# A change to a kernel

A Trainium2 kernel in Tile. Each change is traced through the code before it is run; then its result is given, and at the end why.

## The inputs

From the reference program:

~~~python
kernel_name = 'mk_gnn_resnorm_d1_gnn_r8_220b8f'
_drawn_inputs = setup_inputs
def setup_inputs(seed: int=0):
    np.random.seed(seed)
    _w = jnp.asarray
    def _rec_inputs():
        import jax
        import jax.numpy as jnp
        _gk = jax.random.key(seed)
        x = -0.0005121 + 1.001 * jax.random.normal(jax.random.fold_in(_gk, 1), (6250, 64), jnp.float32)
        _s = jax.random.randint(jax.random.fold_in(_gk, 2), (100000,), 0, 6250, jnp.int32)
        _d = jax.random.randint(jax.random.fold_in(_gk, 3), (100000,), 0, 6250, jnp.int32)
        _loop = jnp.arange(6250, dtype=jnp.int32)
        src = jnp.concatenate([_s, _d, _loop])
        dst = jnp.concatenate([_d, _s, _loop])
        _o = jnp.argsort(dst, stable=True)
        src = src[_o]
        dst = dst[_o]
        edge_attr_64 = -8.16379e-05 + 0.999858 * jax.random.normal(jax.random.fold_in(_gk, 11), (206250, 64), jnp.float32)
        return (x, src, dst, edge_attr_64)
    x, src, dst, edge_attr_64 = _rec_inputs()
    def _L0_gnn_setup():
        import jax, jax.numpy as jnp
        import numpy as np
        N = 6250
        EG = 200000
        IN = 64
        OUT = 64
        H = 4
        D = OUT // H
        key = jax.random.key(seed)
        ks = jax.random.split(key, 12)
        s = 1.0 / np.sqrt(IN)
        return {'x': jax.random.normal(ks[0], (N, IN), jnp.float32), 'edge_attr': jax.random.normal(ks[1], (EG, IN), jnp.float32), 'edge_index': jax.random.randint(ks[2], (2, EG), 0, N, jnp.int32), 'Wq': jax.random.uniform(ks[3], (OUT, IN), jnp.float32, -s, s), 'bq': jax.random.uniform(ks[4], (OUT,), jnp.float32, -s, s), 'Wk': jax.random.uniform(ks[5], (OUT, IN), jnp.float32, -s, s), 'bk': jax.random.uniform(ks[6], (OUT,), jnp.float32, -s, s), 'We': jax.random.uniform(ks[7], (OUT, IN), jnp.float32, -s, s), 'be': jax.random.uniform(ks[8], (OUT,), jnp.float32, -s, s), 'Wv': jax.random.uniform(ks[9], (OUT, IN), jnp.float32, -s, s), 'bv': jax.random.uniform(ks[10], (OUT,), jnp.float32, -s, s)}
    _L0_gnn_all = _L0_gnn_setup()
    _L0_gnn_in = {k: v for k, v in _L0_gnn_all.items() if k in ('Wq', 'bq', 'Wk', 'bk', 'We', 'be', 'Wv', 'bv')}
    del _L0_gnn_all
    return {'x': x, 'src': src, 'dst': dst, 'edge_attr_64': edge_attr_64, 'L0_gnn_Wq': _L0_gnn_in['Wq'], 'L0_gnn_bq': _L0_gnn_in['bq'], 'L0_gnn_Wk': _L0_gnn_in['Wk'], 'L0_gnn_bk': _L0_gnn_in['bk'], 'L0_gnn_We': _L0_gnn_in['We'], 'L0_gnn_be': _L0_gnn_in['be'], 'L0_gnn_Wv': _L0_gnn_in['Wv'], 'L0_gnn_bv': _L0_gnn_in['bv']}
def setup_inputs(seed=0):
    import zlib
    import numpy as np
    out = dict(_drawn_inputs(seed))
    spreads = {}
    factors = {'L0_gnn_bq': 2.919}
    for name, (base, spread) in spreads.items():
        noise = np.random.default_rng([zlib.crc32(name.encode()), seed]).standard_normal(out[name].shape)
        drawn = base * np.exp(spread * noise) if base else spread * noise
        out[name] = jnp.asarray(drawn.astype(out[name].dtype))
    for name, factor in factors.items():
        out[name] = (out[name] * factor).astype(out[name].dtype)
    return out
~~~

## The kernel

This version passes the check below. Parts that the changes do not touch are left out, as marked.

~~~python
from contextlib import ExitStack
import concourse.bass as bass
import concourse.tile as tile
from concourse import mybir
from concourse._compat import with_exitstack
F32 = mybir.dt.float32
BF16 = mybir.dt.bfloat16
I32 = mybir.dt.int32
AF = mybir.ActivationFunctionType
OP = mybir.AluOpType
AX = mybir.AxisListType
P = 128
N = 6250
C = 64
H = 4
D = C // H
E = 206250
T = -(-E // P)
G = 8
NG = -(-T // G)
STEPS = [(g, 2) for g in range(0, NG - 8, 2)] + [(g, 1) for g in range(NG - 8, NG)]
NS = len(STEPS)
NR2 = 112
ONES = NS - 8
WHOLE = NS - 2
LG = 2
RG = 16
NB = 50
NR = P * NB
RING = 8
STEP = 31
SLACK = 27
BATCHES = 16, 32, 47
KEYS = 26 * 8
W = 42
CB = 10
KVB = 5
XG = 4
TB = 4
PAD = N
SPARE = N + 1
TABLES = 4
BIG = N // P
REST = N - BIG * P
def tiles_of(g):
    return min(G, T - g * G)
def tiles_in(s):
    return sum(tiles_of(g) for g in groups_of(s))
def groups_of(s):
    return range(STEPS[s][0], STEPS[s][0] + STEPS[s][1])
BATCH = 4
UNITS = NB // 2
MOST = 4
def first_unit(g):
    return 15 * (g // 2) + 7 * (g % 2)
def when(k):
    return max(g for g in range(2 * k // 15 + 2) if first_unit(g) <= k)
LAST = max(m for m in range(1, NG) if when(UNITS * m - 1) + 6 < NG)
BEGIN = [when(UNITS * m) for m in range(LAST)]
READY = [when(UNITS * m + UNITS - 1) for m in range(LAST)]
PICKED = [(READY[m] + 4, READY[m] + 6) for m in range(LAST)]
ALL_PICKED = {g for pair in PICKED for g in pair}
assert len(ALL_PICKED) == 2 * LAST and min(ALL_PICKED) > 6
assert all(BEGIN[m + 1] > BEGIN[m] + 2 for m in range(LAST - 1))
def place_of(g):
    s = max(s for s in range(NS) if STEPS[s][0] <= g)
    return s, (g - STEPS[s][0]) * G
def is_picked(g, j):
    return g in ALL_PICKED and j >= tiles_of(g) - 2
def about_where(g):
    return STEP * g + g // 32
def layer_norm(nc, pool, acc, p, b):
    mean = pool.tile([P, b], F32, name="mean")[:p]
# ... lines 74 to 76 left out
    sq = pool.tile([P, b, C], F32, name="sq")[:p]
    nc.scalar.activation(sq, acc, AF.Square)
    var = pool.tile([P, b], F32, name="var")[:p]
# ... lines 80 to 85 left out
def tile_gnn(ctx: ExitStack, tc: tile.TileContext, x, xT, wT, bias, beT, weT, eT, src, src_rows, dst,
             dst_rows, out):
    nc = tc.nc
    consts = ctx.enter_context(tc.tile_pool(name="consts", bufs=1))
    dram = ctx.enter_context(tc.tile_pool(name="dram", bufs=1, space=bass.MemoryType.DRAM))
    ctx.enter_context(tc.manual_schedule())
    kv_tab = dram.tile([NR, 2 * C], F32, name="kv_tab")
    q3_tab = dram.tile([NR, 3 * C], BF16, name="q3_tab")
    key_tab = dram.tile([NR2, 2 * G * P], BF16, name="key_tab")
    kv_v = kv_tab.rearrange("(p b) c -> p b c", p=P)
    q3_v = q3_tab.rearrange("(p b) (i c) -> p b i c", p=P, i=3)
    src_i = consts.tile([P, T], I32, name="src_i")
    dst_i = consts.tile([P, T], I32, name="dst_i")
    kvs = [consts.tile([P, 2 * G, 2 * C], F32, name=f"kv{i}") for i in range(KVB)]
    def kv_of(g):
        s = max(s for s in range(NS) if STEPS[s][0] <= g)
        j = (g - STEPS[s][0]) * G
        return kvs[s % KVB][:, j:j + G, :]
    diff = consts.tile([P, P], I32, name="diff")
    nc.gpsimd.iota(diff, pattern=[[1, P]], base=0, channel_multiplier=-1)
    row_i = consts.tile([P, 1], I32, name="row_i")
    nc.gpsimd.iota(row_i, pattern=[[0, 1]], base=0, channel_multiplier=1)
    ident = consts.tile([P, P], F32, name="ident")
    ident_b = consts.tile([P, P], BF16, name="ident_b")
    row = consts.tile([P, 1], F32, name="row")
    row3 = consts.tile([P, 1], F32, name="row3")
    from_row = consts.tile([P, 1], F32, name="from_row")
    upper = consts.tile([P, 1], F32, name="upper")
    half_b = consts.tile([P, 1], BF16, name="half_b")
    row_b = consts.tile([P, 1], BF16, name="row_b")
    minus_row3 = consts.tile([P, 1], F32, name="minus_row3")
    one_p = consts.tile([P, 1], F32, name="one_p")
    ones_b = consts.tile([3, P], BF16, name="ones_b")
    key = consts.tile([P, T, 2], BF16, name="key")
    key_i = consts.tile([P, KEYS], I32, name="key_i")
    base = consts.tile([2, NR2], I32, name="base")
    above = consts.tile([P, 7, 32], F32, name="above")
    below = consts.tile([P, 7, 32], F32, name="below")
    n_wide = consts.tile([1, 1], I32, name="n_wide")
    we_sb = consts.tile([P, 2 * C], F32, name="we_sb")
    be_p = consts.tile([3, G, C], BF16, name="be_p")
    wkv = consts.tile([P, 2, 2 * C], F32, name="wkv")
    w2 = consts.tile([P, 2 * C], F32, name="w2")
    bkv_p = consts.tile([3, BATCH, 2 * C], BF16, name="bkv_p")
    parts = consts.tile([P, NB // 2, 3, 2, C], BF16, name="parts")
    be_col = consts.tile([P, 1], F32, name="be_col")
    acc = consts.tile([P, RING, C], F32, name="acc")
    loads = ctx.enter_context(tc.tile_pool(name="loads", bufs=4))
    windows = ctx.enter_context(tc.tile_pool(name="windows", bufs=8))
    B = BIG + 1
    y = consts.tile([P, B, C], F32, name="y")
    y_flat = y.rearrange("p b c -> p (b c)")
    early = y_flat.bitcast(BF16)
    early_to = [early[:3 * W, k * G * P:(k + 1) * G * P].rearrange("p (j e) -> p j e", j=G) for k in range(4)]
    early_from = early[:, 4 * G * P:4 * G * P + BATCH * P]
    early_odd = y_flat[:, 2 * G * P + BATCH * P // 2:][:, :BATCH * P].bitcast(I32)
    ET, QW, at = {}, {}, {}
    SRC, FROM, ODD, KB, TO = ({} for _ in range(5))
    def fetch_edges(q):
        lo, hi = q * LG * G // 2, min((q + 1) * LG * G, T) // 2
        et = loads.tile([P, LG * G // 2, P], F32, name="et")
        nc.sync.dma_start(et[:, :hi - lo, :], eT[:, lo:hi, :])
        for g in range(q * LG, min((q + 1) * LG, NG)):
            ET[g] = et[:, (g % LG) * G // 2:(g % LG + 1) * G // 2, :]
    def fetch_queries(g):
        if g % RG == 0:
            for i in range(2):
                _, vs = nc.values_load_multi_w_load_instructions(
                    base[i:i + 1, g // 2:(g + RG) // 2], engines=[mybir.EngineType.SP], min_val=0,
                    max_val=N, skip_runtime_bounds_check_because="the least of some destinations")
                for k, v in enumerate(vs):
                    at[g + 2 * k + i] = v
        QW[g] = windows.tile([3 * W, C], BF16, name="qw")
        nc.sync.dma_start(QW[g], q3_tab[bass.ds(at[g], W), :].rearrange("n (i c) -> (n i) c", i=3))
    def fetch_sources(m, pool):
        if m < LAST:
            SRC[m] = pool.tile([P, BATCH * P], I32, name="srcs")
            nc.sync.dma_start(SRC[m], src_rows[m:m + 1, :].to_broadcast([P, BATCH * P]))
    def sources(m, from_, odd):
        if m < LAST:
            FROM[m], ODD[m] = from_, odd
            nc.scalar.activation(FROM[m], SRC[m], AF.Identity, bias=from_row, scale=0.5)
            nc.vector.tensor_scalar(ODD[m], SRC.pop(m), 1, None, op0=OP.bitwise_and)
    def fetch_keys(g, pool):
        n = tiles_of(g) * P
        KB[g] = pool.tile([3 * W, G * P], BF16, name="kb", bufs=4)
        nc.sync.dma_start(KB[g][:, :n], key_tab[g // 2:g // 2 + 1, g % 2 * G * P:][:, :n]
                          .to_broadcast([3 * W, n]))
    def onehot_rows(g, to):
        n = tiles_of(g)
        TO[g] = to
        nc.scalar.activation(TO[g][:, :n, :],
                             KB.pop(g)[:, :n * P].rearrange("p (j e) -> p j e", j=n),
                             AF.Square, bias=minus_row3[:3 * W])
    def onehot_rows_rest(g):
        n = tiles_of(g)
        nc.scalar.activation(TO[g][:, :n, :], TO[g][:, :n, :], AF.Relu, bias=one_p[:3 * W],
                             scale=-1.0)
    def keys(t0):
        n = min(KEYS, T - t0)
        nc.vector.tensor_scalar(key_i[:, :n], dst_i[:, t0:t0 + n], P - 1, None, op0=OP.bitwise_and)
        nc.vector.tensor_copy(key[:, t0:t0 + n], key_i[:, :n, None].to_broadcast([P, n, 2]))
    def gather_kv(g, j):
        t = g * G + j
        return nc.gpsimd.indirect_dma_start(
            out=kv_of(g)[:, j, :], out_offset=None, in_=kv_tab[:, :],
            in_offset=bass.IndirectOffsetOnAxis(ap=src_i[:, t:t + 1], axis=0))
    def lots(s):
        some = []
        for g in groups_of(s):
            js = [j for j in range(tiles_of(g)) if not is_picked(g, j)]
            some += [(g, js[:len(js) // 2]), (g, js[len(js) // 2:])]
        return some
    def behind(ins, other):
        tc.add_manual_dep(ins.ins, other.ins.name, mybir.DependencyInfo(
            mybir.DependencyClass.Sync, mybir.DependencyReason.DATA), reason="lots")
    def gather(lot):
        (g, js), after = lot
        for j in js:
            ins = gather_kv(g, j)
            if j == js[0]:
                behind(ins, after)
    with tc.tile_pool(name="nodes", bufs=1) as nodes, \
            tc.tile_pool(name="chunks", bufs=2) as chunks, \
            tc.tile_pool(name="npsum", bufs=4, space=bass.MemoryType.PSUM) as npsum:
        about_i = nodes.tile([NG // 2, 2], I32, name="about_i")
        nc.gpsimd.iota(about_i, pattern=[[STEP, 2]], base=0, channel_multiplier=2 * STEP)
        from_i = nodes.tile([P, 7, 32], I32, name="from_i")
        nc.gpsimd.iota(from_i, pattern=[[32 * STEP + 1, 7], [STEP, 32]], base=P - SLACK,
                       channel_multiplier=0)
        over_i = nodes.tile([P, 6], I32, name="over_i")
        nc.gpsimd.iota(over_i, pattern=[[-16, 6]], base=-16, channel_multiplier=1)
        three_i = nodes.tile([P, W], I32, name="three_i")
        nc.gpsimd.iota(three_i, pattern=[[-3, W]], base=-3, channel_multiplier=1)
        slots = [kv.rearrange("p t c -> p (t c)") for kv in kvs]
        x_nodes = slots[1][:, :30 * C], slots[3][:, :20 * C]
        by_rows = x.rearrange("(p b) c -> p (b c)", b=NB)
        src_x = nodes.tile([P, XG * G], I32, name="src_x")
        nc.scalar.dma_start(src_x, src[:, :XG * G])
        w_sb = nodes.tile([C + 1, 3 * C], F32, name="w_sb")
# ... lines 226 to 228 left out
        tab = tables.enter_context(tc.tile_pool(name="tables", bufs=1))
        xT_sb = tab.tile([C + 1, NR], F32, name="xT_sb")
        rows_i = tab.tile([NR2, 2, G * P], I32, name="rows_i")
        key_rows = tab.tile([NR2, 2, G * P], BF16, name="key_rows")
# ... lines 233 to 242 left out
        bkv_all = nodes.tile([P, 2 * C], F32, name="bkv_all")
        nc.sync.dma_start(bkv_all, bias[:, :2 * C].to_broadcast([P, 2 * C]))
        bkv_sb = nodes.tile([3, 2 * C], F32, name="bkv_sb")
        nc.sync.dma_start(bkv_sb, bias[:, :2 * C].to_broadcast([3, 2 * C]))
        be_sb = nodes.tile([3, C], F32, name="be_sb")
# ... lines 248 to 253 left out
        XS = [x_rows[:, g * G:(g + 1) * G, :] for g in range(XG)]
        first_tiles = [(g, j) for g in range(XG) for j in range(G)]
        mark = []
        def collect(g, j):
            ins = nc.gpsimd.indirect_dma_start(
                out=XS[g][:, j, :], out_offset=None, in_=x[:, :],
                in_offset=bass.IndirectOffsetOnAxis(ap=src_x[:, g * G + j:g * G + j + 1], axis=0))
            if mark:
                behind(ins, mark[-1])
        for _ in range(G):
            collect(*first_tiles.pop(0))
        about = nodes.tile([NG // 2, 2], F32, name="about")
        over = nodes.tile([P, 6], F32, name="over")
        more32 = nodes.tile([P, 1], F32, name="more32")
        three = nodes.tile([P, W], F32, name="three")
        def numbers():
            nc.vector.tensor_scalar(ident, diff, 0.0, None, op0=OP.is_equal)
            nc.vector.tensor_copy(ident_b, ident)
            nc.vector.tensor_copy(row, row_i)
        def expected():
            nc.vector.tensor_copy(about, about_i)
            nc.vector.tensor_scalar(over, over_i, -0.5, None, op0=OP.is_gt)
            nc.vector.tensor_reduce(more32, over, axis=AX.X, op=OP.add)
            nc.vector.tensor_scalar(about, about, more32[:NG // 2], None, op0=OP.add)
        def thirds_of():
            nc.vector.tensor_scalar(three, three_i, -0.5, None, op0=OP.is_gt)
            nc.vector.tensor_reduce(row3, three, axis=AX.X, op=OP.add)
            nc.vector.tensor_scalar(row3, row3, 3.0, None, op0=OP.mult)
            nc.vector.tensor_scalar(minus_row3, row3, -1.0, None, op0=OP.mult)
        def constants():
            nc.vector.tensor_scalar(from_row, row, -float(NB // 2), P + 0.75, op0=OP.mult, op1=OP.add)
            nc.vector.tensor_scalar(upper, row, C - 0.5, None, op0=OP.is_gt)
            nc.vector.tensor_copy(row_b, row_i)
            nc.vector.tensor_scalar(row_i, row_i, 1, None, op0=OP.arith_shift_right)
            nc.vector.tensor_scalar(half_b, row_i, P + 1.0, None, op0=OP.add)
            nc.vector.memset(one_p, 1.0)
            nc.vector.memset(ones_b, 1.0)
        def three_parts(out_, values, n, times):
            part = nodes.tile([3, n], BF16, name="part", bufs=2)
            mask = nodes.tile([3, 1], F32, name="mask", bufs=2)
            cut = nodes.tile([3, n], F32, name="cut", bufs=2)
            nc.vector.memset(cut, 0.0)
            for i in range(3):
                nc.vector.tensor_copy(part, values)
                nc.vector.tensor_scalar(mask, row[:3], float(i), None, op0=OP.is_equal)
                nc.vector.scalar_tensor_tensor(cut, part, mask, cut, op0=OP.mult, op1=OP.add)
                if i < 2:
                    nc.vector.tensor_sub(values, values, part)
            nc.vector.tensor_copy(out_, cut[:, None, :].to_broadcast([3, times, n]))
        def weights():
            nc.vector.tensor_scalar(wkv[:, :, :C], wkv[:, :, :C], 1.0 / D ** 0.5, None, op0=OP.mult)
            nc.vector.tensor_scalar(bkv_all[:, :C], bkv_all[:, :C], 1.0 / D ** 0.5, None, op0=OP.mult)
            nc.vector.tensor_add(w2, wkv[:, 0], wkv[:, 1])
            nc.vector.tensor_scalar(bkv_sb[:, :C], bkv_sb[:, :C], 1.0 / D ** 0.5, None, op0=OP.mult)
        most = nodes.tile([NR2, 2], F32, name="most")
        least = nodes.tile([NR2, 2], F32, name="least")
        def destinations():
            turned = npsum.tile([2, NR2], F32, name="ps")
# ... lines 312 to 315 left out
            off = nodes.tile([NG // 2, 2], F32, name="off")
# ... lines 317 to 321 left out
            wide = nodes.tile([NR2, 1], F32, name="wide")
            nc.vector.tensor_reduce(wide, most, axis=AX.X, op=OP.add)
            one = nodes.tile([NR2, 1], F32, name="one")
            nc.vector.memset(one, 1.0)
            for i in range(2):
                nc.vector.tensor_scalar(key_rows[:, i], rows_i[:, i], least[:, i:i + 1], 3.0,
                                        op0=OP.subtract, op1=OP.mult)
            return wide, one
        def masks():
            nc.vector.tensor_scalar(from_i, from_i, P - 1, None, op0=OP.bitwise_and)
            from_f = nodes.tile([P, 7, 32], F32, name="from_f")
            nc.vector.tensor_copy(from_f, from_i)
            nc.vector.tensor_scalar(above, from_f, row, None, op0=OP.is_le)
            nc.vector.tensor_scalar(below, from_f, row, None, op0=OP.is_gt)
        q3 = nodes.tile([P, NB, 3, C], BF16, name="q3")
        late = []
        def rest_of_q():
            q, two = late.pop(0)
            nc.scalar.activation(q3[:, two, 1], q, AF.Copy)
            nc.vector.tensor_sub(q3[:, two, 2], q, q3[:, two, 1])
        for i in range(NB // CB):
            bs = slice(i * CB, (i + 1) * CB)
            kv_sb = chunks.tile([P, CB, 2 * C], F32, name="kv_sb")
            for b in range(0, CB, 2):
                two = slice(i * CB + b, i * CB + b + 2)
                ps = npsum.tile([P, 2, 3 * C], F32, name="ps")
                for u in range(2):
                    c0 = (i * CB + b + u) * P
                    mark.append(nc.tensor.matmul(ps[:, u, :], xT_sb[:, c0:c0 + P], w_sb, start=True,
                                                 stop=True))
                nc.scalar.activation(kv_sb[:, b:b + 2, :], ps[:, :, :2 * C], AF.Copy)
                q = ps[:, :, 2 * C:]
                nc.scalar.activation(q3[:, two, 0], q, AF.Copy)
                nc.vector.tensor_sub(q, q, q3[:, two, 0])
                late.append((q, two))
                if len(late) > 1:
                    rest_of_q()
                place = i, b
                if b == 2 and i + 1 < NB // CB:
                    nc.vector.memset(xT_sb[C:C + 1, (i + 1) * CB * P:(i + 2) * CB * P], 1.0)
                if place == (0, 6):
# ... lines 363 to 383 left out
                if place == (3, 4):
                    three_parts(bkv_p, bkv_sb, 2 * C, BATCH)
                if place == (3, 8):
                    wide, one = destinations()
# ... lines 388 to 390 left out
                if first_tiles:
                    collect(*first_tiles.pop(0))
            nc.sync.dma_start(kv_v[:, bs, :], kv_sb)
            if i == 0:
# ... lines 395 to 405 left out
        pw = npsum.tile([1, 1], F32, name="ps")
# ... lines 407 to 410 left out
        late_pool = later.enter_context(tc.tile_pool(name="later", bufs=1))
# ... lines 412 to 418 left out
        def x_turned(g, h):
            tp = npsum.tile([P, 2, P], F32, name="tp", bufs=2)
            for u in range(2):
                j = 4 * h + 2 * u
                nc.tensor.transpose(tp[:, u, :], XS[g][:, j:j + 2, :].rearrange("p j c -> p (j c)"),
                                    ident)
            xe = nodes.tile([P, 2, P], F32, name="xe", bufs=2)
            nc.scalar.activation(xe, tp, AF.Copy)
            return xe
        def first_kv(g, h, xe):
            pv = npsum.tile([P, 4, 2 * C], F32, name="pv", bufs=2)
            for u in range(2):
                nc.tensor.matmul(pv[:, 2 * u:2 * u + 2, :], xe[:, u, :], wkv, start=True, stop=True)
            return nc.vector.tensor_add(kv_of(g)[:, 4 * h:4 * h + 4, :], pv,
                                        bkv_all[:, None, :].to_broadcast([P, 4, 2 * C]))
        def parts_of_x(i, part):
            us = slice(i * 5, (i + 1) * 5)
            xu = x_nodes[i // 3].rearrange("p (u t c) -> p u t c", t=2, c=C)[:, i % 3 * 5:][:, :5]
            if part == 2:
                nc.vector.tensor_sub(parts[:, us, 2], xu, parts[:, us, 1])
            else:
                nc.scalar.activation(parts[:, us, part], xu, AF.Copy)
                if part == 0:
                    nc.vector.tensor_sub(xu, xu, parts[:, us, 0])
        order = [(g, h) for g in range(XG) for h in range(2)]
        xe = x_turned(*order[0])
        for k in range(3):
            parts_of_x(k, 0)
        for i, gh in enumerate(order):
            following = x_turned(*order[i + 1]) if i + 1 < len(order) else None
            added = first_kv(*gh, xe)
            xe = following
            if i:
                gather(((lots(2) + lots(3))[i - 1], added))
            if i < 3:
                parts_of_x(i, 1)
                parts_of_x(i, 2)
            if i in (3, 4):
                parts_of_x(i, 0)
                parts_of_x(i, 1)
                parts_of_x(i, 2)
            if i == 3:
                sources(0, early_from, early_odd)
                keys(0)
            if i % 2:
                onehot_rows(i // 2, early_to[i // 2])
                onehot_rows_rest(i // 2)
        gather(((lots(2) + lots(3))[-1], added))
        for b in range(RING):
            nc.sync.dma_start(acc[:, b, :], x[b * P:(b + 1) * P, :])
        later.close()
    def edge_values(pe, et, n):
        nc.tensor.matmul(pe[:, :n, :], ones_b, be_p[:, :n, :], start=True, stop=False,
                         skip_group_check=True)
        for u in range(n // 2):
            nc.tensor.matmul(pe[:, 2 * u:2 * u + 2, :], et[:, u, :], we_sb, start=False,
                             stop=u == n // 2 - 1, skip_group_check=True)
    rv = nc.values_load(n_wide[0:1, 0:1], min_val=0, max_val=NR2 * 4)
    with tc.If(rv == 0) as branch:
        with tc.tile_pool(name="work", bufs=2) as work, \
                tc.tile_pool(name="accp", bufs=1) as accp, \
                tc.tile_pool(name="fixed", bufs=1, space=bass.MemoryType.PSUM) as fixed, \
                tc.tile_pool(name="psum", bufs=1, space=bass.MemoryType.PSUM) as psum:
            OH, OF, EB, TERM, MSG, SCORE, HOT = ({} for _ in range(7))
            still = fixed.tile([P, 4 * P], F32, name="still")
            col = still[:, :C].bitcast(BF16)
            block2 = still[:, C:C + NB].bitcast(BF16).rearrange("p (b c) -> p b c", c=2)
            nc.tensor.transpose(col, row_b[:, 0:1].to_broadcast([P, P]), ident_b)
            nc.tensor.transpose(still[:, C:C + NB].bitcast(BF16), half_b[:2 * NB].to_broadcast([2 * NB, P]),
                                ident_b[:2 * NB, :2 * NB])
            room = fixed.tile([P, 4 * P], F32, name="room")
            pa = room[:, :3 * C]
            sum_ = room[:, 3 * C:4 * C]
            px = [fixed.tile([P, 4 * P], F32, name=f"pick{k}") for k in range(2)]
            xs = [accp.tile([P, 4 * P], F32, name=f"x{k}") for k in range(2)]
            ee = fixed.tile([P, G // 2, P], F32, name="ee")
            qq = fixed.tile([P, G // 2, P], F32, name="qq")
            qe = [fixed.tile([P, G, C], F32, name=f"qe{k}") for k in range(2)]
            def rooms_of(m):
                return px[m % 2].rearrange("p (j c) -> p j c", j=BATCH)
            def pairs(ap):
                return ap.rearrange("p (a b) -> p a b", b=2)
            def from_odd():
                return (work.tile([P, BATCH * P], BF16, name="from"),
                        work.tile([P, BATCH * P], I32, name="odd"))
            def pieces(g):
                some, k, end = [], max(first_unit(g), 0), min(first_unit(g + 1), UNITS * LAST)
                while k < end:
                    some.append((k, min(end, k + MOST, (k // UNITS + 1) * UNITS)))
                    k = some[-1][1]
                return some
            def hots(k, end):
                m, lo, hi = k // UNITS, k % UNITS, (end - 1) % UNITS + 1
                HOT[k] = work.tile([P, MOST, BATCH * P], BF16, name="hot", bufs=6)
                shape = [P, hi - lo, BATCH * P // 2, 2]
                nc.vector.tensor_tensor(
                    HOT[k][:, :hi - lo].rearrange("p b (a c) -> p b a c", c=2),
                    pairs(FROM[m])[:, None].to_broadcast(shape),
                    block2[:, lo:hi, None, :].to_broadcast(shape), op=OP.is_equal)
            def picks(todo):
                for k, end in todo:
                    hot = HOT.pop(k)
                    for w in range(k, end):
                        m, u = w // UNITS, w % UNITS
                        for part in range(3):
                            product(px[m % 2], parts[:, u, part].rearrange("p t c -> p (t c)"),
                                             hot[:, w - k, :], start=u == 0 and part == 0,
                                             stop=u == UNITS - 1 and part == 2)
            def picked(m):
                nc.vector.scalar_tensor_tensor(xs[m % 2], ODD.pop(m), upper, px[m % 2], op0=OP.is_equal,
                                               op1=OP.mult)
            def picked_kv(m):
                rooms = rooms_of(m)
                product(rooms, ones_b, bkv_p, start=True, stop=False, skip_group_check=True)
                for j in range(BATCH):
                    product(rooms[:, j], xs[m % 2][:, j * P:(j + 1) * P], w2,
                                     start=False, stop=j == BATCH - 1, skip_group_check=True)
            def place_kv(m):
                for i, g in enumerate(PICKED[m]):
                    n = tiles_of(g)
                    nc.scalar.activation(kv_of(g)[:, n - 2:n, :], rooms_of(m)[:, 2 * i:2 * i + 2], AF.Copy)
            mark = []
            def product(*aps, **kw):
                mark.append(nc.tensor.matmul(*aps, **kw))
            def edges(g):
                n = tiles_of(g) // 2
                product(ee[:, :n, :], we_sb, ET[g][:, :n, :], start=True, stop=True)
            def biased(g):
                n = tiles_of(g) // 2
                EB[g] = work.tile([P, G // 2, P], F32, name="eb")
                nc.scalar.activation(EB[g][:, :n], ee[:, :n], AF.Identity, bias=be_col)
            def queries(g):
                n = tiles_of(g)
                for u in range(2):
                    product(qq[u * C:(u + 1) * C, :n // 2, :], QW[g], TO[g][:, u:n:2, :],
                                     start=True, stop=True)
            def terms(g):
                n = tiles_of(g) // 2
                TERM[g] = work.tile([P, G // 2, P], F32, name="term")
                nc.vector.tensor_mul(TERM[g][:, :n], EB.pop(g)[:, :n], qq[:, :n])
            def turn(g):
                for u in range(tiles_of(g) // 2):
                    nc.tensor.transpose(qe[g % 2][:, 2 * u:2 * u + 2, :].rearrange("p j c -> p (j c)"),
                                        TERM[g][:, u, :], ident)
            def onehot_edges(s):
                n, t0 = tiles_in(s), STEPS[s][0] * G
                if s <= ONES or (s - ONES) % 2 == 0:
                    OH[s] = work.tile([P, 2 * G, P], BF16, name="of")
                else:
                    OH[s] = OH[s - 1][:, G:]
                shape = [P, n, P // 2, 2]
                nc.vector.tensor_tensor(OH[s].rearrange("p t (a c) -> p t a c", c=2)[:, :n],
                                        pairs(col)[:, None].to_broadcast(shape),
                                        key[:, t0:t0 + n, None, :].to_broadcast(shape),
                                        op=OP.is_equal)
            def products(g):
                n = tiles_of(g)
                prod = work.tile([P, G, C], F32, name="prod", bufs=1)
                nc.vector.tensor_mul(prod[:, :n, :], kv_of(g)[:, :n, :C], qe[g % 2][:, :n, :])
                SCORE[g] = work.tile([P, G, H], F32, name="score", bufs=3)
                score = SCORE[g][:, :n]
                nc.vector.tensor_reduce(score, prod[:, :n, :].rearrange("p g (h d) -> p g h d", h=H),
                                        axis=AX.X, op=OP.add)
                nc.vector.tensor_scalar(score, score, -5.0, 5.0, op0=OP.max, op1=OP.min)
            def weigh(g):
                score = SCORE[g][:, :tiles_of(g)]
                nc.scalar.activation(score, score, AF.Exp)
            def message(g):
                s, k = place_of(g)
                n = tiles_of(g)
                if s < WHOLE:
                    if k == 0:
                        MSG[s] = work.tile([P, 2 * G, 3, C], BF16, name="msg")
                    to = qe[g % 2][:, :n, :]
                else:
                    MSG[s] = kvs[(s - 2) % KVB][:, G:, :C]
                    to = MSG[s][:, :n, :]
# ... lines 596 to 598 left out
            def part_of(g, i):
                s, k = place_of(g)
                n = tiles_of(g)
                return qe[g % 2][:, :n, :], MSG[s][:, k:k + n, i, :]
            def keep(g, i):
                left, part = part_of(g, i)
                nc.scalar.activation(part, left, AF.Copy)
            def take(g, i):
                left, part = part_of(g, i)
                nc.vector.tensor_sub(left if i == 0 else part_of(g, 2)[1], left, part)
            def widen(s):
                n = tiles_in(s)
                OF[s] = kvs[s % KVB][:, G:, :]
                nc.scalar.activation(OF[s][:, :n, :], OH[s][:, :n, :], AF.Copy)
            def pa_of(s):
                return {NS - 3: px[0][:, :3 * C], NS - 2: px[1][:, :C], NS - 1: pa[:, :C]}.get(s, pa)
            def sums(s):
                n = tiles_in(s)
                for j in range(n):
                    product(pa_of(s), (OF if s >= WHOLE else OH)[s][:, j, :],
                            MSG[s][:, j].rearrange("p i c -> p (i c)") if s < WHOLE else MSG[s][:, j, :],
                            start=j == 0, stop=j == n - 1,
                                     skip_group_check=True)
            def mask_of(mask, s):
                g = STEPS[s][0]
                return mask[:, g // 32, g % 32:g % 32 + 1]
            def first_row(s):
                return about_where(STEPS[s][0]) - SLACK
            def add(s):
                b = first_row(s) // P
                what = pa_of(s)
                if s < WHOLE:
                    nc.vector.tensor_reduce(sum_, what.rearrange("p (i c) -> p c i", i=3), axis=AX.X,
                                            op=OP.add)
                    what = sum_
                for k, mask in ((b, above), (b + 1, below)):
                    if 0 <= k < BIG + 1:
                        slot = acc[:, k % RING]
                        nc.vector.scalar_tensor_tensor(slot, what, mask_of(mask, s), slot,
                                                       op0=OP.mult, op1=OP.add)
            stats = accp.tile([P, B, 2], F32, name="stats")
            rstd = accp.tile([P, B], F32, name="rstd")
            due = {b: min([s for s in range(NS) if first_row(s) >= (b + 1) * P] + [NS])
                   for b in range(B)}
            assert due[B - 3] <= NS - 4 and due[B - 2] < NS and first_row(NS - 1) // P == B - 1
            assert BATCHES[-1] == B - 2
            def close(b):
                slot = acc[:, b % RING]
                nc.vector.tensor_copy(y[:, b, :], slot)
                if b + RING < B:
                    n = P if b + RING < BIG else REST
                    nc.sync.dma_start(slot[:n], x[(b + RING) * P:(b + RING) * P + n, :])
            def spreads(b):
                six = work.tile([P, 6], F32, name="six")
                nc.vector.bn_stats(six, y[:, b, :])
                nc.vector.bn_aggr(stats[:, b, :], six)
            def roots(lo, hi):
                nc.vector.tensor_scalar(rstd[:, lo:hi], stats[:, lo:hi, 1], 1e-5, None, op0=OP.add)
                nc.scalar.activation(rstd[:, lo:hi], rstd[:, lo:hi], AF.Sqrt)
            def scales(lo, hi):
                nc.vector.reciprocal(rstd[:, lo:hi], rstd[:, lo:hi])
            def norm(b):
                nc.vector.tensor_scalar(y[:, b, :], y[:, b, :], stats[:, b, 0:1], rstd[:, b:b + 1],
                                        op0=OP.subtract, op1=OP.mult)
                n = P if b < BIG else REST
                nc.sync.dma_start(out[b * P:b * P + n, :], y[:n, b, :])
            def last_add(s):
                nc.vector.scalar_tensor_tensor(y[:, B - 1, :], pa_of(s), mask_of(above, s), y[:, B - 1, :],
                                               op0=OP.mult, op1=OP.add)
            closed, scaled, normed = 0, 0, 0
            step_of = {g: s for s in range(NS) for g in groups_of(s)}
            ends = {groups_of(s)[-1]: s for s in range(NS)}
            fetch_sources(1, work)
            for g in range(4, 6):
                fetch_keys(g, work)
            fetch_edges(2)
            for g in range(2):
                edges(g)
                biased(g)
                queries(g)
                terms(g)
            turn(0)
            edges(2)
            biased(2)
            for mc in pieces(0):
                hots(*mc)
            for g in range(NG + 1):
                now, before = g < NG, g > 0
                todo, ahead = pieces(g), pieces(g + 1)
                going, where = [], []
                if g < 2:
                    going = lots(4)[2 * g:2 * g + 2]
                elif now and step_of[g] + KVB - 1 < NS:
                    going = lots(step_of[g] + KVB - 1)
                    going = going[:2] if g == groups_of(step_of[g])[0] else going[2:]
                if g % LG == 0 and g + 3 * LG < NG:
                    fetch_edges(g // LG + 3)
                if g + 1 in BEGIN[1:]:
                    fetch_sources(BEGIN.index(g + 1) + 1, work)
                if g + 4 < NG:
                    fetch_queries(g + 4)
                if g + 6 < NG:
                    fetch_keys(g + 6, work)
                done = [s for s in range(NS) if groups_of(s)[-1] + 2 == g]
                parted = now and step_of[g] < WHOLE
                if now:
                    products(g)
                    weigh(g)
                for mc in ahead[:1]:
                    hots(*mc)
                if now:
                    message(g)
                if g + 4 < NG:
                    onehot_rows(g + 4, work.tile([3 * W, G, P], BF16, name="to", bufs=4))
                if parted:
                    keep(g, 0)
                for mc in ahead[1:]:
                    hots(*mc)
                if parted:
                    take(g, 0)
                if g > groups_of(ONES - 1)[-1]:
                    for s in done:
                        add(s)
                if g - 1 in READY:
                    picked(READY.index(g - 1))
                where.append(mark[-1])
                if g + 3 < NG:
                    edges(g + 3)
                if g - 2 in READY:
                    picked_kv(READY.index(g - 2))
                picks(todo[:1])
                where.append(mark[-1])
                picks(todo[1:])
                if g + 1 < NG:
                    turn(g + 1)
                if g + 2 < NG:
                    queries(g + 2)
                if g - 1 in ends and now:
                    sums(ends[g - 1])
                if g + 4 < NG:
                    onehot_rows_rest(g + 4)
                if parted:
                    keep(g, 1)
                if g + 3 < NG:
                    biased(g + 3)
                if g - 1 in BEGIN:
                    sources(BEGIN.index(g - 1) + 1, *from_odd())
                if g - 2 in READY:
                    place_kv(READY.index(g - 2))
                assert len(going) <= len(where)
                for lot in zip(going, where):
                    gather(lot)
                for h in ([g] if g < NG - 3 else []) + ([g + 1] if NG - 4 <= g < NG - 1 else []):
                    if h not in ends:
                        continue
                    s = ends[h]
                    t0 = STEPS[s][0] * G
                    for t in range(t0, t0 + tiles_in(s)):
                        if t and t % KEYS == 0:
                            keys(t)
                    onehot_edges(s)
                    if s >= WHOLE:
                        widen(s)
                if parted:
                    take(g, 1)
                if g <= groups_of(ONES - 1)[-1]:
                    for s in done:
                        add(s)
                if g + 2 < NG:
                    terms(g + 2)
                if done:
                    while closed < B - 2 and due[closed] <= done[-1] + 1:
                        close(closed)
                        spreads(closed)
                        closed += 1
                    if closed in BATCHES and closed > scaled:
                        roots(scaled, closed)
                        scales(scaled, closed)
                        scaled = closed
                    for _ in range(3):
                        if normed < scaled:
                            norm(normed)
                            normed += 1
            sums(NS - 1)
            close(B - 2)
            spreads(B - 2)
            assert normed == B - 2
            roots(B - 2, B - 1)
            close(B - 1)
            last_add(NS - 1)
            spreads(B - 1)
            roots(B - 1, B)
            scales(B - 2, B - 1)
            norm(B - 2)
            scales(B - 1, B)
            norm(B - 1)
    with branch.Else():
        sums = [dram.tile([NR, C], F32, name=f"sums{i}") for i in range(TABLES)]
        with tc.tile_pool(name="gconsts", bufs=1) as gc, \
                tc.tile_pool(name="gloads", bufs=3) as loads, \
                tc.tile_pool(name="ggath", bufs=3) as gath, \
                tc.tile_pool(name="gwork", bufs=1) as work, \
                tc.tile_pool(name="gpsum", bufs=2, space=bass.MemoryType.PSUM) as psum:
            zeros = gc.tile([P, CB * C], F32, name="zeros")
            nc.vector.memset(zeros, 0.0)
            for s in sums:
                for i in range(0, NB, CB):
                    nc.scalar.dma_start(s.rearrange("(p n) c -> p (n c)", p=P)[:, i * C:(i + CB) * C],
                                        zeros)
            q_tab = dram.tile([NR, C], F32, name="q_tab")
            q_sb = gc.tile([P, NB, C], F32, name="q_sb")
            parts = gc.tile([P, NB, 3, C], BF16, name="parts")
            nc.sync.dma_start(parts, q3_v)
            nc.vector.tensor_add(q_sb, parts[:, :, 1], parts[:, :, 2])
            nc.vector.tensor_add(q_sb, q_sb, parts[:, :, 0])
            nc.sync.dma_start(q_tab.rearrange("(p b) c -> p b c", p=P), q_sb)
            upto = gc.tile([P, P], F32, name="upto")
            nc.vector.tensor_scalar(upto, diff, 0.0, None, op0=OP.is_le)
            spare = gc.tile([P, 1], F32, name="spare")
            nc.vector.tensor_scalar(spare, row, float(SPARE), None, op0=OP.add)
            dst_f = gc.tile([P, T], F32, name="dst_f")
            nc.vector.tensor_copy(dst_f, dst_i)
            dst_s = gc.tile([P, T], F32, name="dst_s")
            nc.vector.tensor_scalar(dst_s, dst_f, spare, None, op0=OP.subtract)
            ET, Q, AGG, IDX = {}, {}, {}, {}
            def load(g):
                n = tiles_of(g) // 2
                ET[g] = loads.tile([P, G // 2, P], F32, name="get")
                nc.sync.dma_start(ET[g][:, :n, :], eT[:, g * G // 2:g * G // 2 + n, :])
            def gather(g, j):
                if j == 0:
                    Q[g] = gath.tile([P, G, C], F32, name="gq")
                t = g * G + j
                if g >= 2 * 4 or is_picked(g, j):
                    gather_kv(g, j)
                nc.gpsimd.indirect_dma_start(
                    out=Q[g][:, j, :], out_offset=None, in_=q_tab[:, :],
                    in_offset=bass.IndirectOffsetOnAxis(ap=dst_i[:, t:t + 1], axis=0))
            def scatter(g, j):
                nc.gpsimd.indirect_dma_start(
                    out=sums[(g * G + j) % TABLES][:, :],
                    out_offset=bass.IndirectOffsetOnAxis(ap=IDX[g][:, j:j + 1], axis=0),
                    in_=AGG[g][:, j, :], in_offset=None, compute_op=OP.add)
            def compute(g):
                n = tiles_of(g)
                t0 = g * G
                same = work.tile([P, G, P], F32, name="same")
                count = work.tile([P, G], F32, name="count")
                for b in range(n // 4):
                    pb = psum.tile([P, 4, P], F32, name="gpb")
# ... lines 849 to 856 left out
                rows = work.tile([P, G], F32, name="rows")
                nc.vector.scalar_tensor_tensor(rows[:, :n], count[:, :n], 1.0, dst_s[:, t0:t0 + n],
                                               op0=OP.is_equal, op1=OP.mult)
                IDX[g] = work.tile([P, G], I32, name="idx", bufs=3)
                nc.vector.tensor_scalar(IDX[g][:, :n], rows[:, :n], spare, None, op0=OP.add)
                pe = psum.tile([P, G, C], F32, name="gpe")
                edge_values(pe, ET[g], n)
                prod = work.tile([P, G, C], F32, name="gprod")
                nc.vector.tensor_mul(prod[:, :n, :], kv_of(g)[:, :n, :C], Q[g][:, :n, :])
                nc.vector.tensor_mul(prod[:, :n, :], prod[:, :n, :], pe[:, :n, :])
                score = work.tile([P, G, H], F32, name="gscore")
# ... lines 868 to 873 left out
                AGG[g] = work.tile([P, G, C], F32, name="agg", bufs=2)
                msg = work.tile([P, G, C], F32, name="gmsg")
# ... lines 876 to 878 left out
                pa = psum.tile([P, G, C], F32, name="gpa")
# ... lines 880 to 886 left out
            for g in range(NG + 1):
# ... lines 888 to 891 left out
                for j in range(G):
                    if g + 2 < NG and j < tiles_of(g + 2):
                        gather(g + 2, j)
                    if g and j < tiles_of(g - 1):
                        scatter(g - 1, j)
        with tc.tile_pool(name="last", bufs=1) as last:
            B = BIG + 1
            def both(move, side, ap):
                move(side[:, :BIG, :], ap[:P * BIG, :].rearrange("(p n) c -> p n c", p=P))
                move(side[:REST, BIG, :], ap[P * BIG:N, :])
            acc = last.tile([P, B, C], F32, name="gacc")
            nc.vector.memset(acc[:, BIG, :], 0.0)
            both(nc.sync.dma_start, acc, x)
            for i, s in enumerate(sums):
                part = last.tile([P, B, C], F32, name="part", bufs=2)
                nc.vector.memset(part[:, BIG, :], 0.0)
                both((nc.sync, nc.scalar)[i % 2].dma_start, part, s)
                nc.vector.tensor_add(acc, acc, part)
            layer_norm(nc, last, acc, P, B)
            nc.sync.dma_start(out[:P * BIG, :].rearrange("(p n) c -> p n c", p=P), acc[:, :BIG, :])
            nc.sync.dma_start(out[P * BIG:N, :], acc[:REST, BIG, :])
def kernel(x, src, dst, edge_attr_64, L0_gnn_Wq, L0_gnn_bq, L0_gnn_Wk, L0_gnn_bk,
# ... lines 914 to 917 left out
    def padded(a, n, value=0):
        a = np.asarray(a)
        return np.concatenate([a, np.full((n - a.shape[0], *a.shape[1:]), value, a.dtype)])
    def whole(a):
        return np.ascontiguousarray(np.asarray(a))
    x = whole(x)
    edges = padded(edge_attr_64, P * T).reshape(T // 2, 2, P, C)
    arrays = {
# ... lines 926 to 933 left out
        "in_src_rows": padded(src, P * T).reshape(T, P)[
            [g * G + tiles_of(g) - 2 + j for pair in PICKED for g in pair for j in range(2)]]
            .reshape(LAST, BATCH * P),
        "in_dst": whole(padded(dst, P * T, PAD).reshape(T, P).T),
        "in_dst_rows": padded(dst, NR2 * 2 * G * P, PAD).reshape(NR2, 2, G * P),
    }
    nc = bacc.Bacc("TRN2", target_bir_lowering=False, num_devices=1)
    args = [nc.dram_tensor(n, a.shape, mybir.dt.from_np(a.dtype), kind="ExternalInput").ap()
            for n, a in arrays.items()]
    args.append(nc.dram_tensor("out", (N, C), F32, kind="ExternalOutput").ap())
    with tile.TileContext(nc) as tc:
        tile_gnn(tc, *args)
    return run_bass_kernel_spmd(nc, [arrays], core_ids=[0]).results[0]["out"]
~~~

## The check

Each version is built for the chip and then run in the instruction-level simulator with its race detector on. The run must end, and the outputs must be finite and agree with the reference within bounds. A version can fail by a data race, a semaphore race, a deadlock, NaN or inf, wrong values, a read of memory that it has not written, or a refusal by the build. The simulator fills memory that was never written with NaN and refuses most reads of bytes that still belong to an earlier tile. Tile gives a tile its slot at its first write; tiles of one tag take their slots in the order in which the code first writes them, while other ready work may be reordered; a deadlock over slots is found when the kernel is built.

## Change 1, to the kernel above

~~~diff
--- before.py
+++ after.py
@@ -515,15 +515,18 @@
                     HOT[k][:, :hi - lo].rearrange("p b (a c) -> p b a c", c=2),
                     pairs(FROM[m])[:, None].to_broadcast(shape),
                     block2[:, lo:hi, None, :].to_broadcast(shape), op=OP.is_equal)
+            def first_of(todo):
+                return [(k, w) for k, end in todo for w in range(k, end)][:2]
+            def rest_of(todo):
+                return [(k, w) for k, end in todo for w in range(k, end)][2:]
             def picks(todo):
-                for k, end in todo:
-                    hot = HOT.pop(k)
-                    for w in range(k, end):
-                        m, u = w // UNITS, w % UNITS
-                        for part in range(3):
-                            product(px[m % 2], parts[:, u, part].rearrange("p t c -> p (t c)"),
-                                             hot[:, w - k, :], start=u == 0 and part == 0,
-                                             stop=u == UNITS - 1 and part == 2)
+                for k, w in todo:
+                    hot = HOT[k]
+                    m, u = w // UNITS, w % UNITS
+                    for part in range(3):
+                        product(px[m % 2], parts[:, u, part].rearrange("p t c -> p (t c)"),
+                                         hot[:, w - k, :], start=u == 0 and part == 0,
+                                         stop=u == UNITS - 1 and part == 2)
             def picked(m):
                 nc.vector.scalar_tensor_tensor(xs[m % 2], ODD.pop(m), upper, px[m % 2], op0=OP.is_equal,
                                                op1=OP.mult)
@@ -719,22 +722,22 @@
                 if g > groups_of(ONES - 1)[-1]:
                     for s in done:
                         add(s)
-                if g - 1 in READY:
-                    picked(READY.index(g - 1))
+                if g - 2 in READY:
+                    picked(READY.index(g - 2))
                 where.append(mark[-1])
                 if g + 3 < NG:
                     edges(g + 3)
-                if g - 2 in READY:
-                    picked_kv(READY.index(g - 2))
-                picks(todo[:1])
-                where.append(mark[-1])
-                picks(todo[1:])
+                picks(first_of(todo))
+                if g - 1 in ends and now:
+                    sums(ends[g - 1])
                 if g + 1 < NG:
                     turn(g + 1)
                 if g + 2 < NG:
                     queries(g + 2)
-                if g - 1 in ends and now:
-                    sums(ends[g - 1])
+                where.append(mark[-1])
+                if g - 2 in READY:
+                    picked_kv(READY.index(g - 2))
+                picks(rest_of(todo))
                 if g + 4 < NG:
                     onehot_rows_rest(g + 4)
                 if parted:
~~~

### Trace

1. The hunks, in order.
 - Hunk 1: `first_of(todo)` and `rest_of(todo)` flatten pieces into (k, w) pairs and split them after two. `picks` takes pairs and indexes `HOT[k]` in place of `HOT.pop(k)`. It touches tag `hot` (bufs=6), PSUM banks `px[m % 2]`, and the start/stop flags.
 - Hunk 2a: `picked(m)` moves from iteration READY[m]+1 to READY[m]+2. It touches `ODD[m]` (tag `odd` in pool `work`, bufs=2), `px[m % 2]` and `xs[m % 2]`.
 - Hunk 2b: `picked_kv(m)` moves behind turn, queries and sums. `sums` moves ahead of turn. The second `where` mark is taken after queries, and the remaining picks come last.

2. Numbers for the later steps. T = ceil(206250/128) = 1612 and NG = 202. `first_unit` gives g=0:0, 1:7, 2:15, 3:22, 4:30, 5:37, 6:45, 7:52, 8:60, 9:67, 10:75. UNITS = 25. BEGIN[0]=when(0)=0, BEGIN[1]=when(25)=3, BEGIN[2]=when(50)=6, BEGIN[3]=when(75)=10. READY[0]=when(24)=3, READY[1]=when(49)=6, READY[2]=when(74)=9. LAST is limited by when(25m-1)+6 < 202, that is about 58 batches, so all of these exist.

3. Hunk 1: do the new pairs cover the same units in the same order? At g=0, pieces(0) is (0,4),(4,7). `first_of` gives (0,0),(0,1) and `rest_of` gives (0,2),(0,3),(4,4),(4,5),(4,6). At g=3 the pieces are (22,25),(25,29),(29,30): first_of gives units 22 and 23, rest_of gives 24 to 29. Concatenated, the list is the old loop. `w - k` indexes `hot` as before. `start=u == 0 and part == 0` still comes first in a batch and the stop last, so each group in a bank opens once. At g=NG pieces are capped by UNITS*LAST, so both lists are empty. Closed.

4. Does `HOT[k]` without the pop hold a slot of `hot`? The dictionary keeps a Python reference, but a tile's release depends on its accessors. `OH[s]`, `MSG[s]` and `QW[g]` are never popped either, and their tags cycle. As for order, hots at iteration g are for pieces(g+1), and at most four pieces of each neighbouring iteration are alive. The number of pieces is unchanged, and their last reader stays in the same iteration. Vector's hots for g+1 wait at most for picks of earlier iterations. No cycle appears here.

5. PSUM bank of the delayed `picked(m)`: can a pick of batch m+2 write `px[m % 2]` before the read? For m=0, picked now runs at g=5. Picks at g=5 are units 37 to 44, batch 1, bank px[1]. Batch 2 begins in g=6. For m=1, picked runs at g=8; units 60 to 66 belong to batch 2, px[0], and batch 3 begins at g=10. In general the READY iteration plus the two after it hold at most 7+15 = 22 further units, fewer than 25. So px[m % 2] is still batch m's when `picked` reads it, and `picked_kv` overwrites it later in the same iteration. The accesses meet in one tile, which Tile orders. Closed.

6. `xs[m % 2]`: written by `picked(m)` and read by `picked_kv(m)` in the same iteration, with the write earlier in code. `place_kv(m)` at READY+2 still follows `picked_kv`, before PICKED's first use at READY+4. Closed by `if g - 2 in READY: place_kv(...)`.

7. `ODD[m]`: does its longer life fit tag `odd` with two slots? The tile is made in `from_odd()`: `work.tile([P, BATCH * P], I32, name="odd")`, and pool `work` has bufs=2. It is first written in `sources` by `nc.vector.tensor_scalar(ODD[m], SRC.pop(m), 1, ...)`, called when `g - 1 in BEGIN`, with m = index+1.
 - m=0: `early_odd`, a view of `y`, no slot.
 - g=1: sources(1), first `odd` tile, slot 0.
 - g=4: sources(2), second `odd` tile, slot 1.
 - g=7: sources(3), third `odd` tile, which needs the slot of ODD[1].
 ODD[1]'s only reader is `picked(1)`. Before the change it ran at READY[1]+1 = 7, earlier in the body than `sources`, so the slot was free. Now `if g - 2 in READY` places it at g = 8. So the write of ODD[3] in iteration 7 needs a slot that is released only by an instruction of iteration 8.

8. Can that wait be met? Both instructions are on VectorE: `nc.vector.tensor_scalar(ODD[3], ...)` and `nc.vector.scalar_tensor_tensor(xs[1], ODD.pop(1), upper, px[1], ...)`. The Trainium skill's page "PSUM — Partial Sum Buffer" states that VectorE's queue is strict FIFO, so a queued earlier instruction that waits cannot be passed on the chip. The kernel enters `tc.manual_schedule()`, which points to the written order being kept. Then the third `odd` tile waits for a release that stands behind it in the same queue: a cycle.

9. Could reordering hoist `picked(1)` over the blocked write? Its data depends on batch 1's picks (last unit 49, at g=6) and on xs[1], none of which needs ODD[3]. A free reordering could therefore break the cycle, but the manual schedule speaks against one. Later batches vary: sources(4) at BEGIN[3]+1 = 11 needs ODD[2], whose picked is at READY[2]+2 = 11 and comes earlier in the body, which fits. The clash arises wherever BEGIN[m+1] equals READY[m], and m=1 is the first that matters.

10. Tag `from`: FROM[1] is read last by hots for units up to 49, issued by iteration 6, before sources(3) at g=7. No clash there.

11. Remaining moves. `sums(ends[g - 1])` reads OH and MSG made in earlier iterations, and `take(g-1, 1)` precedes it in code. It writes `pa` (or px for the last steps, long after the last picks), before `add` at +2. `turn(g + 1)` writes the other `qe`, reading TERM from terms(g+1) of iteration g-1. `where` still has two marks, so `assert len(going) <= len(where)` holds. Making a gather wait on queries(g+2) adds no backward wait, as queries read QW and TO filled earlier.

12. Weighing: values, flags and banks stay right. The one fault is the `odd` tag, with three tiles alive at g=7 and two slots, the third written before the first's last read on the same in-order engine. The forecast is a deadlock over slots, found while the kernel is built; the small remaining chance is a scheduler that lifts `picked(1)` ahead.

Verdict before the run: it deadlocks (chance of passing: 6 in 100).

### Result

The version deadlocked.

~~~text
DeadlockException: Deadlock detected!
Tile odd_1590 (needed by I-1592, InstTensorScalarPtr from kernel.py::168) is waiting for a slot of tag 'odd' (without tag= or offset=, a tile's tag is its name) of pool 'work' (bufs=2); all of that tag's slots are held by odd_1045, odd_1322.
If the tiles on a line above must be live at the same time, raise bufs= for their tag or give some of them another tag.
  line 947, in kernel: with tile.TileContext(nc) as tc:
~~~

## Trying a fix

Step 7 found it: `odd_1590` is ODD[3], `odd_1045` and `odd_1322` are ODD[1] and ODD[2]. Of those moved, the fault's line is `picked`. ODD[m] must be written after `picked(m - 2)`; writing it one iteration later keeps the delay and two buffers.

~~~diff
--- before.py
+++ after.py
@@ -166,4 +166,6 @@
             FROM[m], ODD[m] = from_, odd
             nc.scalar.activation(FROM[m], SRC[m], AF.Identity, bias=from_row, scale=0.5)
+    def odds(m):
+        if m < LAST:
             nc.vector.tensor_scalar(ODD[m], SRC.pop(m), 1, None, op0=OP.bitwise_and)
     def fetch_keys(g, pool):
@@ -460,4 +462,5 @@
             if i == 3:
                 sources(0, early_from, early_odd)
+                odds(0)
                 keys(0)
             if i % 2:
@@ -747,4 +750,6 @@
                 if g - 1 in BEGIN:
                     sources(BEGIN.index(g - 1) + 1, *from_odd())
+                if g - 2 in BEGIN:
+                    odds(BEGIN.index(g - 2) + 1)
                 if g - 2 in READY:
                     place_kv(READY.index(g - 2))
~~~

`odds(m)` runs at BEGIN[m-1]+2; `picked(m - 2)` runs at READY[m-2]+2, no later and earlier in the body, so the slot is free. FROM[m] stays early enough for `hots`. SRC[m] lives one iteration longer, but its slot is refilled for m+2 only at BEGIN[m+1]-1, at least three iterations after that. No memory is added. The remaining risk is a second fault in the reordered PE work that the build failure hid. Chance of passing: 88 in 100.

The patched version passed the check.

The run confirms that the patched version builds and passes, though it was not run on a chip. The patch cures the fault for the check: ODD[3] is now written at g=8, after `picked(1)`. No part of the change is undone; what is given up is one iteration of slack for the `ODD` write, with `SRC[m]` held that much longer. Both hunks passed together with the patch; neither was tested alone.

## Why change 1 failed

The deciding rule is that a tile gets its slot at its first write, once the last access of the slot's holder is ordered before it; the code's iteration numbers and the message together show that this was not met for `ODD[3]`. In the first kernel `picked(1)` stood at g=7, earlier in the body than `sources`, and that order protected the two slots.

On a chip. The build stops while the instructions are being ordered, so no program exists and nothing reaches a chip.

The trace in hindsight. Step 7 decided it, and its count of slots holds. Steps 8 and 9 rested on a guess that `tc.manual_schedule()` keeps the written order; the result bears it out, as nothing lifted `picked(1)` over the blocked write.

Step 4's "at most four pieces" for each iteration holds, but it would allow eight tiles for six slots; a tighter count fits: 7 or 8 units with one batch boundary give at most three, and two neighbouring iterations (15 units) hold at most one batch boundary, so together they need at most five of the six slots of `hot`. The message names only tag `odd`, and the patched version showed no second fault.

To carry over. When the last access of a tile moves later, or the first write of a later tile of its tag moves earlier, recount how many tiles of that tag are alive at that first write in the order that the schedule keeps, and compare that count with `bufs`.
